# A change to a kernel

A Trainium2 kernel in Tile. Each change is traced through the code before it is run; then its result is given, and at the end why.

## The kernel

This version passes the check below. Parts that the changes do not touch are left out, as marked.

~~~python
from contextlib import ExitStack
import concourse.bass as bass
import concourse.tile as tile
from concourse import mybir
from concourse.masks import make_identity
from concourse._compat import with_exitstack
F32 = mybir.dt.float32
U32 = mybir.dt.uint32
AF = mybir.ActivationFunctionType
ALU = mybir.AluOpType
AX = mybir.AxisListType
PSUM = bass.MemoryType.PSUM
DRAM = bass.MemoryType.DRAM
P = 128
EPS = 1e-5
BLK = 16
def _layernorm(nc, small, src, dst, mhalf):
    st = small.tile([P, 6], F32, tag="st", name="st")
    nc.vector.bn_stats(st, src)
    mv = small.tile([P, 2], F32, tag="mv", name="mv")
    nc.vector.bn_aggr(mv, st)
    ve = small.tile([P, 1], F32, tag="ve", name="ve")
    nc.vector.tensor_scalar(ve, mv[:, 1:2], EPS, None, ALU.add)
    rstd = small.tile([P, 1], F32, tag="rstd", name="rstd")
    nc.gpsimd.tensor_tensor(rstd, ve, mhalf, ALU.pow)
    nc.vector.tensor_scalar(dst, src, mv[:, 0:1], rstd, ALU.subtract, ALU.mult)
def _clamp_gate(nc, pool, out, src, mul):
    sgn = pool.tile([P, src.shape[-1]], F32, tag="sgn", name="sgn")
    nc.vector.tensor_scalar(sgn, src, 0.0, 2.0 * mul, ALU.is_ge, ALU.mult)
    mag = pool.tile([P, src.shape[-1]], F32, tag="mag", name="mag")
    nc.scalar.activation(mag, src, AF.Abs)
    nc.vector.tensor_scalar(mag, mag, 0.25, None, ALU.max)
    nc.vector.scalar_tensor_tensor(out, sgn, mul, mag, ALU.subtract, ALU.mult)
def _fp4_steps(nc, work, small, src, dst, n, slope0, first):
    nb = n // BLK
    blocks = lambda t: t.rearrange("p (b k) -> p b k", k=BLK)
    spread = lambda t: t.unsqueeze(2).to_broadcast([P, nb, BLK])
    magic = float(2**21 + 1)
    t = {}
    def scales():
        am = small.tile([P, nb], F32, tag="am", name="am")
        nc.vector.tensor_reduce(am, blocks(src), AX.X, ALU.max, apply_absolute_value=True)
        sc = t["sc"] = small.tile([P, nb], F32, tag="sc", name="sc")
        nc.vector.tensor_scalar(sc, am, 1.0 / 6.0, 1e-12, ALU.mult, ALU.max)
        rs = small.tile([P, nb], F32, tag="rs", name="rs")
        nc.vector.reciprocal(rs, sc)
        xn = t["xn"] = work.tile([P, n], F32, tag="xn", name="xn")
        first.tensor_tensor(blocks(xn), blocks(src), spread(rs), ALU.mult)
    def leads():
        a = t["a"] = work.tile([P, n], F32, tag="a", name="a")
        nc.scalar.activation(a, t["xn"], AF.Abs)
        e = t["e"] = work.tile([P, n], F32, tag="e", name="e")
        nc.scalar.activation(e, a, AF.Identity, bias=slope0, scale=2.2)
    def rounds():
        a, e, xn = t.pop("a"), t.pop("e"), t["xn"]
        nc.vector.scalar_tensor_tensor(e, a, 2.0, e, ALU.add, ALU.max)
        nc.vector.tensor_scalar(e.bitcast(U32), e.bitcast(U32), 0xFFE00000, None, ALU.bitwise_and)
        nc.vector.scalar_tensor_tensor(xn, e, magic, xn, ALU.mult, ALU.add)
        nc.vector.scalar_tensor_tensor(xn, e, -magic, xn, ALU.mult, ALU.add)
    def values():
        xn = t.pop("xn")
        to = xn if dst is None else dst
        nc.gpsimd.tensor_tensor(blocks(to), blocks(xn), spread(t.pop("sc")), ALU.mult)
        return to
    return scales, leads, rounds, values
def _fp4(*args):
    for step in _fp4_steps(*args):
        step()
@with_exitstack
def mamba_then_fp4_ffn(
    ctx: ExitStack,
    tc: tile.TileContext,
    x: bass.AP,
# ... lines 74 to 87 left out
):
    nc = tc.nc
    L, DM = x.shape
    DI = w_outT.shape[0]
    FF = w_gate.shape[0]
    NS = a_log.shape[2]
    RK = w_dtT.shape[0]
    NK = DM // P
    ND = DI // P
    NF = FF // P
    T = 512
    NJ = T // P
    NC = L // T
    NH = 4
    DH = ND // NH
    GN = 2
    NG = NS // GN
    glob = ctx.enter_context(tc.tile_pool(name="glob", bufs=1))
    dram = ctx.enter_context(tc.tile_pool(name="dram", bufs=1, space=DRAM))
    small = ctx.enter_context(tc.tile_pool(name="small", bufs=4))
    ident = glob.tile([P, P], F32, tag="ident", name="ident")
    make_identity(nc, ident)
    mhalf = glob.tile([P, 1], F32, tag="mhalf", name="mhalf")
    nc.gpsimd.memset(mhalf, -0.5)
    eps = glob.tile([P, 1], F32, tag="eps", name="eps")
    nc.gpsimd.memset(eps, EPS)
    slope0 = glob.tile([P, 1], F32, tag="slope0", name="slope0")
    nc.gpsimd.memset(slope0, -1.72)
    sc = glob.tile([P, NK], F32, tag="silu_c", name="silu_c")
    mo = [dram.tile([T, DM], F32, tag=f"mo_{k}", name=f"mo_{k}") for k in range(NC)]
    wqs = {
        key: dram.tile([P, a, b], F32, tag=f"wq_{key}", name=f"wq_{key}")
        for key, a, b in (("g", NK, FF), ("u", NK, FF))
    }
    rows = dram.tile([3, DM], F32, tag="rows", name="rows")
    with ExitStack() as ma:
        wp = ma.enter_context(tc.tile_pool(name="wa", bufs=1))
        xp = ma.enter_context(tc.tile_pool(name="xp", bufs=3))
        xcp = ma.enter_context(tc.tile_pool(name="xcp", bufs=2 * ND + 4))
        zp = ma.enter_context(tc.tile_pool(name="zp", bufs=2))
        w_o = wp.tile([P, ND, DM], F32, tag="w_o", name="w_o")
        cw = wp.tile([P, ND, 4], F32, tag="cw", name="cw")
        bdt = wp.tile([P, ND], F32, tag="bdt", name="bdt")
        dsk = wp.tile([P, ND], F32, tag="dsk", name="dsk")
        na = wp.tile([P, ND, NS], F32, tag="na", name="na")
        state = wp.tile([P, ND, NS], F32, tag="state", name="state")
        tail = wp.tile([P, ND, 3], F32, tag="tail", name="tail")
        sa = wp.tile([P, NK], F32, tag="sa", name="sa")
        ca1 = wp.tile([P, NK], F32, tag="ca1", name="ca1")
        wi = ma.enter_context(tc.tile_pool(name="wi", bufs=1))
        w_in = wi.tile([P, NK, 2 * DI], F32, tag="w_in", name="w_in")
        w_xp = wi.tile([P, ND, RK + 2 * NS], F32, tag="w_xp", name="w_xp")
        w_dt = wi.tile([RK, DI], F32, tag="w_dt", name="w_dt")
        s1 = ma.enter_context(tc.tile_pool(name="s1", bufs=1))
        s2 = ma.enter_context(tc.tile_pool(name="s2", bufs=2))
        scr = ma.enter_context(tc.tile_pool(name="scr", bufs=2, space=DRAM))
        SLOT_S = NG * DH
        SLOT_C = NH * SLOT_S
        NSLOT = NC * SLOT_C
        hT, xcs, bcd, dbcs, deltas, dus, zs, ys, bct, xts, pend = ({} for _ in range(11))
        events = {}
        BEGIN, MID, GAP, END = range(4)
        def at(slot, moment, fn, *args):
            events.setdefault((slot, moment), []).append((fn, args))
        def run(slot, moment):
            for fn, args in events.pop((slot, moment), ()):
                fn(*args)
        pools = {}
        def run_all(slot):
            for moment in range(4):
                run(slot, moment)
        def mm_tile(name):
            return pools["mm"].tile([P, T], F32, tag="mm", name=name)
        def cv_tile(name):
            return pools["cv"].tile([P, T], F32, tag="cv", name=name)
        def load_x(k, j):
            xt = xp.tile([P, DM], F32, tag="x", name=f"x_{k}_{j}")
            nc.sync.dma_start(xt, x[k * T + j * P : k * T + (j + 1) * P, :])
            xts["n", k, j] = xt
        def norm_sum(k, j):
            xt = xts["n", k, j]
            su = small.tile([P, 1], F32, tag="su", name="su")
            nc.scalar.activation(xt, xt, AF.Copy, accum_out=su)
            nm = small.tile([P, 1], F32, tag="nm", name="nm")
            nc.scalar.activation(nm, su, AF.Copy, scale=-1.0 / DM)
            pend["nm", k, j] = nm
        def norm_var(k, j):
            xt, nm = xts["n", k, j], pend["nm", k, j]
            xh = s1.tile([P, DM], F32, tag="xh", name=f"xh_{k}_{j}")
            ss = small.tile([P, 1], F32, tag="ss", name="ss")
            nc.scalar.activation(xh, xt, AF.Square, bias=nm, accum_out=ss)
            ve = small.tile([P, 1], F32, tag="ve", name="ve")
            nc.scalar.activation(ve, ss, AF.Identity, bias=eps, scale=1.0 / DM)
            pend["ve", k, j] = ve
            pend["xh", k, j] = xh
        def norm_rstd(k, j):
            rstd = small.tile([P, 1], F32, tag="rstd", name="rstd")
            nc.gpsimd.tensor_tensor(rstd, pend.pop(("ve", k, j)), mhalf, ALU.pow)
            pend["rstd", k, j] = rstd
        def norm_x(k, j):
            nm, rstd = pend.pop(("nm", k, j)), pend.pop(("rstd", k, j))
            off = small.tile([P, 1], F32, tag="off", name="off")
            nc.scalar.activation(off, nm, AF.Copy, scale=rstd)
            nc.scalar.activation(
                pend["xh", k, j], xts.pop(("n", k, j)), AF.Identity, bias=off, scale=rstd
            )
        def norm_t(k, j):
            if j == 0:
                hT[k] = s2.tile([P, NK, T], F32, tag="hT", name=f"hT_{k}")
            xh = pend.pop(("xh", k, j))
            pt = cv_tile(f"pt_{k}_{j}")
            for f in range(NK):
                nc.tensor.transpose(pt[:, f * P : (f + 1) * P], xh[:, f * P : (f + 1) * P], ident)
            pend["pt", k, j] = pt
        def norm_out(k, j):
            pt = pend.pop(("pt", k, j))
            for f in range(NK):
                nc.scalar.activation(
                    hT[k][:, f, j * P : (j + 1) * P], pt[:, f * P : (f + 1) * P],
                    AF.Identity, bias=sa[:, f : f + 1], scale=ca1[:, f : f + 1],
                )
        def in_proj(k, o, ps):
            for f in range(NK):
                nc.tensor.matmul(
                    ps, lhsT=w_in[:, f, o : o + P], rhs=hT[k][:, f, :],
                    start=(f == 0), stop=(f == NK - 1),
                )
        def conv_mm(k, d):
            v = cv_tile(f"cv_{k}_{d}")
            in_proj(k, d * P, v)
            pend["v", k, d] = v
        def conv_diag(k, d):
            taps = s1.tile([P, 4, P], F32, tag="taps", name=f"taps_{k}_{d}")
            for i in range(4):
                nc.scalar.activation(taps[:, i, :], ident, AF.Copy, scale=cw[:, d, i : i + 1])
            pend["taps", k, d] = taps
        def conv_raw(k, d):
            v = pend["v", k, d]
            raw = s2.tile([P, T + 3], F32, tag="raw", name=f"raw_{k}_{d}")
            nc.scalar.activation(raw[:, 3 : T + 3], v, AF.Copy)
            nc.scalar.activation(raw[:, 0:3], tail[:, d, :], AF.Copy)
            nc.scalar.activation(tail[:, d, :], v[:, T - 3 : T], AF.Copy)
            pend["raw", k, d] = raw
        def conv_taps(k, d):
            v, raw, taps = pend["v", k, d], pend["raw", k, d], pend.pop(("taps", k, d))
            for i in range(4):
                nc.tensor.matmul(
                    v, lhsT=taps[:, i, :], rhs=raw[:, i : i + T], start=(i == 0), stop=(i == 3)
                )
        def conv_act(k, d):
            nc.scalar.activation(pend["raw", k, d][:, 0:T], pend["v", k, d], AF.Tanh)
        def conv_out(k, d):
            v, raw = pend.pop(("v", k, d)), pend.pop(("raw", k, d))
            xc = xcp.tile([P, T], F32, tag="xc", name=f"xc_{k}_{d}")
            nc.vector.scalar_tensor_tensor(xc, raw[:, 0:T], 1.0, v, ALU.add, ALU.mult)
            xcs[k, d] = xc
        def x_proj(k, half):
            if half == 0:
                pend["pb", k] = mm_tile(f"pb_{k}")
            pb = pend["pb", k]
            for d in range(half * (ND // 2), (half + 1) * (ND // 2)):
                nc.tensor.matmul(
                    pb[: RK + 2 * NS, :], lhsT=w_xp[:, d, :], rhs=xcs[k, d],
                    start=(d == 0), stop=(d == ND - 1),
                )
        def x_proj_0(k, _):
            x_proj(k, 0)
        def x_proj_1(k, _):
            x_proj(k, 1)
        def x_proj_out(k, _=None):
            pb = pend.pop(("pb", k))
            dbc = s1.tile([RK + 2 * NS, T], F32, tag="dbc", name=f"dbc_{k}")
            nc.scalar.activation(dbc, pb[: RK + 2 * NS, :], AF.Copy)
            bc = scr.tile([2 * NS, T], F32, tag="bc", name=f"bc_{k}")
            nc.sync.dma_start(bc, dbc[RK:, :])
            dbcs[k], bcd[k] = dbc, bc
        def prep_mm(k, h):
            for i in range(DH):
                d = h * DH + i
                pd = mm_tile(f"pd_{k}_{d}") if i % 2 else cv_tile(f"pd_{k}_{d}")
                nc.tensor.matmul(
                    pd, lhsT=w_dt[:, d * P : (d + 1) * P], rhs=dbcs[k][:RK, :], start=True, stop=True
                )
                pend["pd", k, d] = pd
        def prep(k, h):
            delta = s2.tile([P, DH, T], F32, tag="delta", name=f"delta_{k}_{h}")
            for i in range(DH):
                d = h * DH + i
                nc.scalar.activation(
                    delta[:, i, :], pend.pop(("pd", k, d)), AF.Softplus, bias=bdt[:, d : d + 1]
                )
            deltas[k, h] = delta
        def make_du(k, d):
            h, i = divmod(d, DH)
            du = pools["du"].tile([P, T], F32, tag="du", name=f"du_{k}_{h}_{i}")
            nc.gpsimd.tensor_tensor(du, deltas[k, h][:, i, :], xcs[k, h * DH + i], ALU.mult)
            dus[k, h, i] = du
        def z_mm(k, m):
            h, j = m // 2, m % 2 * 2
            pz = mm_tile(f"pz_{k}_{h}_{j}").rearrange("p (b n) -> p b n", b=2)
            o = DI + h * DH * P
            for b in range(2):
                t0 = (j + b) * P
                for f in range(NK):
                    nc.tensor.matmul(
                        pz[:, b, :], lhsT=hT[k][:, f, t0 : t0 + P], rhs=w_in[:, f, o : o + DH * P],
                        start=(b == 0 and f == 0), stop=(f == NK - 1), skip_group_check=True,
                    )
            pend["z", k, h, j] = pz
        def z_act(k, m):
            h, j = m // 2, m % 2 * 2
            if j == 0:
                zs[k, h] = zp.tile([P, NJ, DH * P], F32, tag="z", name=f"z_{k}_{h}")
            nc.scalar.activation(zs[k, h][:, j : j + 2, :], pend["z", k, h, j], AF.Tanh, scale=0.5)
        def z_out(k, m):
            h, j = m // 2, m % 2 * 2
            z = zs[k, h][:, j : j + 2, :]
            nc.vector.scalar_tensor_tensor(z, z, 1.0, pend.pop(("z", k, h, j)), ALU.add, ALU.mult)
        def skip_act(k, d):
            dx = s1.tile([P, T], F32, tag="dx", name=f"dx_{k}_{d}")
            nc.scalar.activation(dx, xcs[k, d], AF.Copy, scale=dsk[:, d : d + 1])
            pend["dx", k, d] = dx
        def add_y(k, h, i, src, start, stop):
            y = ys[k, h]
            for j in range(NJ):
                nc.tensor.matmul(
                    y[:, j, i * P : (i + 1) * P], lhsT=src[:, j * P : (j + 1) * P], rhs=ident,
                    start=start and j % 2 == 0, stop=stop, is_transpose=True, skip_group_check=True,
                )
        def skip(k, d):
            h, i = divmod(d, DH)
            add_y(k, h, i, pend.pop(("dx", k, d)), False, False)
        def gate(k, m):
            h, j = m // 2, m % 2 * 2
            z = zs[k, h][:, j : j + 2, :]
            nc.vector.tensor_tensor(z, z, ys[k, h][:, j : j + 2, :], ALU.mult)
        def gate_t(k, d):
            h, i = divmod(d, DH)
            pg = mm_tile(f"pgt_{k}_{h}_{i}")
            for j in range(NJ):
                nc.tensor.transpose(
                    pg[:, j * P : (j + 1) * P], zs[k, h][:, j, i * P : (i + 1) * P], ident
                )
            pend["pg", k, h, i] = pg
        def gate_out(k, d):
            h, i = divmod(d, DH)
            nc.scalar.activation(xcs[k, h * DH + i], pend.pop(("pg", k, h, i)), AF.Copy)
        def out_mm(k, j, half):
            if half == 0:
                pend["po", k, j] = mm_tile(f"po_{k}_{j}")
            for d in range(half * (ND // 2), (half + 1) * (ND // 2)):
                nc.tensor.matmul(
                    pend["po", k, j], lhsT=xcs[k, d][:, j * P : (j + 1) * P], rhs=w_o[:, d, :],
                    start=(d == 0), stop=(d == ND - 1),
                )
        def out_0(k, j):
            out_mm(k, j, 0)
        def out_1(k, j):
            out_mm(k, j, 1)
        def out_keep(k, j):
            po = xp.tile([P, DM], F32, tag="x", name=f"po_{k}_{j}")
            nc.scalar.activation(po, pend.pop(("po", k, j)), AF.Copy)
            nc.sync.dma_start(mo[k][j * P : (j + 1) * P, :], po)
        FAR = (1, 3, 5, 9, 11, 13)
        LATER = (7, 7, 5, 10, 5, 16, 6, 3, 11, 8, 8, 8, 7, 9, 3, 3)
        def where(slot):
            k, r = divmod(slot, SLOT_C)
            h, r = divmod(r, SLOT_S)
            g, i = divmod(r, DH)
            return k, h, g, i
        def load_bc(n):
            k, h, g, _ = where(n * DH)
            for b, pool in enumerate((pools["b"], pools["c"])):
                t = pool.tile([P, GN, T], F32, tag="bc", name=f"bc{b}_{n}")
                src = bcd[k][b * NS + g * GN : b * NS + (g + 1) * GN, :]
                nc.sync.dma_start(t, src.partition_broadcast(P))
                bct[n, b] = t
        def make_db(slot):
            k, h, g, i = where(slot)
            db = pools["db"].tile([P, GN, T], F32, tag="db", name=f"db_{slot}")
            nc.gpsimd.tensor_tensor(
                db, bct[slot // DH, 0], dus[k, h, i].unsqueeze(1).to_broadcast([P, GN, T]), ALU.mult
            )
            pend["db", slot] = db
        def make_da(slot, q):
            k, h, g, i = where(slot)
            d, n = h * DH + i, g * GN + q
            if q == 0:
                pend["da", slot] = pools["da"].tile([P, GN, T], F32, tag="da", name=f"da_{slot}")
            nc.scalar.activation(
                pend["da", slot][:, q, :], deltas[k, h][:, i, :], AF.Exp, scale=na[:, d, n : n + 1]
            )
        def add_up(slot, hc):
            k, h, g, i = where(slot)
            if g == 0 and i == 0:
                ys[k, h] = pools["y"].tile([P, NJ, DH * P], F32, tag="y", name=f"y_{k}_{h}")
            for q in range(GN):
                add_y(k, h, i, hc[:, q, :], g == 0 and i == 0 and q == 0, g == NG - 1 and q == GN - 1)
        def unit(slot):
            k, h, g, i = where(slot)
            d = h * DH + i
            r = slot % SLOT_S
            far = r in FAR
            db = pend.pop(("db", slot))
            da = hs = pend.pop(("da", slot))
            to = pools["h"].tile([P, GN, T], F32, tag="hp", name=f"hp_{slot}") if far else hs
            if ("carry", slot - 1) in pend:
                nc.scalar.activation(*pend.pop(("carry", slot - 1)), AF.Copy)
            for q in range(GN):
                n = g * GN + q
                nc.vector.tensor_tensor_scan(
                    to[:, q, :], da[:, q, :], db[:, q, :], state[:, d, n : n + 1],
                    ALU.mult, ALU.add,
                )
            if slot + 1 < NSLOT:
                make_da(slot + 1, 0)
            carry = state[:, d, g * GN : (g + 1) * GN]
            run(slot, MID)
            if slot + 1 < NSLOT:
                make_da(slot + 1, 1)
            run(slot, GAP)
            if slot + 2 < NSLOT:
                make_db(slot + 2)
            c_rows = bct[slot // DH, 1]
            if far:
                nc.gpsimd.tensor_copy(carry, to[:, :, T - 1])
                nc.gpsimd.tensor_tensor(to, to, c_rows, ALU.mult)
                add = slot, to
            else:
                hc = pools["h"].tile([P, GN, T], F32, tag="hc", name=f"hc_{slot}")
                if r + 1 in FAR:
                    pend["carry", slot] = carry, hs[:, :, T - 1]
                else:
                    nc.vector.tensor_copy(carry, hs[:, :, T - 1])
                nc.vector.tensor_tensor(hc, hs, c_rows, ALU.mult)
                add = slot, hc
            if LATER[r] < 4:
                add_up(*add)
            else:
                at(slot + LATER[r] // 4, LATER[r] % 4, add_up, *add)
            if i == DH - 1:
                del bct[slot // DH, 0], bct[slot // DH, 1]
            run(slot, END)
        TABLE = {
# ... lines 432 to 471 left out
        steps = {
            "norm": (load_x, norm_sum, norm_var, norm_rstd, norm_x, norm_t, norm_out),
            "conv": (conv_mm, conv_raw, conv_diag, conv_taps, conv_act, conv_out),
            "x_proj": (x_proj_0, x_proj_1, x_proj_out),
            "prep": (prep_mm, prep),
            "du": (make_du,),
# ... lines 478 to 497 left out
        with tc.tile_pool(name="modp", bufs=1, side="right") as mp, tc.tile_pool(
            name="rawp", bufs=3, side="right"
        ) as rp, tc.tile_pool(name="qp", bufs=2, side="right") as qp, tc.tile_pool(
            name="xnp", bufs=3, side="right"
        ) as xnp, tc.tile_pool(name="qsm", bufs=3, side="right") as qsm, tc.tile_pool(
            name="p1", bufs=1, space=PSUM
        ) as p1, tc.tile_pool(name="p2", bufs=2, space=PSUM) as p2, tc.tile_pool(
            name="p3", bufs=3, space=PSUM
        ) as p3:
            pools.update(mm=p2, cv=p3)
            halves = {}
            def on(h, fn, *args):
                halves.setdefault(h, []).append((fn, args))
            class Work:
                @staticmethod
                def tile(shape, dtype, tag, name):
                    full = (xnp if tag == "xn" else qp).tile([P, 2 * DM], dtype, tag=tag, name=name)
                    return full[:, : shape[1]]
            cc = mp.tile([P, NK], F32, tag="cc", name="cc")
# ... lines 517 to 522 left out
            def fetch(m):
                if m >= len(items):
                    return
                _, src, r, nr = items[m]
                raw = rp.tile([P, 2 * DM], F32, tag="raw", name=f"wraw_{m}")[:, : nr * DM]
                nc.sync.dma_start(
                    raw.rearrange("p (b n) -> p b n", b=nr),
                    src[r * P : (r + nr) * P, :].rearrange("(b p) n -> p b n", p=P),
                )
                state_of[m] = _fp4_steps(
                    nc, Work, qsm, raw, None, raw.shape[1], slope0, nc.gpsimd
                )
            def step(m, n):
                state_of[m, n] = state_of[m][n]()
            def turn(m):
                q = state_of.pop((m, 3))
                state_of[m, "pt"] = pts = []
                for b in range(items[m][3]):
                    pt = p2.tile([P, NK, P], F32, tag="pt", name=f"pt_{m}_{b}")
                    for f in range(NK):
                        o = b * DM + f * P
                        nc.tensor.transpose(pt[:, f, :], q[:, o : o + P], ident)
                    pts.append(pt)
            def keep(m):
                key, _, r, _ = items[m]
                for b, pt in enumerate(state_of.pop((m, "pt"))):
                    wt = qp.tile([P, NK, P], F32, tag="wt", name=f"wt_{m}_{b}")
                    nc.scalar.activation(wt, pt, AF.Copy)
                    nc.sync.dma_start(wqs[key][:, :, (r + b) * P : (r + b + 1) * P], wt)
            gates = {}
            def mod_fetch(idx, b):
                wm = mp.tile([P, 2, DM], F32, tag="wm", name=f"wm_{idx}_{b}")
                nc.sync.dma_start(
                    wm,
                    wmod[b * 2 * P : (b + 1) * 2 * P, idx * DM : (idx + 1) * DM].rearrange(
                        "(k p) n -> p k n", p=P
                    ),
                )
                state_of["mod"] = wm
            def mod_mm(idx, b):
                wm = state_of.pop("mod")
                if b == 0:
                    gates[idx] = mm_tile(f"mod_{idx}")
                for k in range(2):
                    nc.tensor.matmul(
                        gates[idx], lhsT=scb[:, 2 * b + k, :], rhs=wm[:, k, :],
                        start=(b == 0 and k == 0), stop=(b == 1 and k == 1),
                    )
            def mod_row(idx):
                row = mp.tile([P, DM], F32, tag="row", name=f"row{idx}")[0:1, :]
                nc.vector.tensor_scalar(row, gates.pop(idx)[0:1, :], float(idx - 3), None, ALU.add)
                nc.sync.dma_start(rows[idx - 3 : idx - 2, :], row)
            def gate_row():
                nc.sync.dma_start(rows[2:3, :], gates["b"][0:1, :])
            def mod_gate(idx, key, mul):
                gates[key] = mp.tile([P, DM], F32, tag={"a": "gate", "b": "row"}[key], name=f"gate_{key}")
                _clamp_gate(nc, mp, gates[key], gates.pop(idx), mul)
            def gate_wo(d):
                nc.gpsimd.tensor_tensor(w_o[:, d, :], w_o[:, d, :], gates["a"], ALU.mult)
            wm = [w_o[:, idx * NK : (idx + 1) * NK, :] for idx in range(2)]
            pc2 = p1.tile([P, 2, NK], F32, tag="pc", name="pc")
            def shift_scale(idx):
                pc = pc2[:, idx, :]
                for f in range(NK):
                    for k in range(NK):
                        nc.tensor.matmul(
                            pc[:, f : f + 1], lhsT=wm[idx][:, k, f * P : (f + 1) * P],
                            rhs=sc[:, k : k + 1], start=(k == 0), stop=(k == NK - 1),
                        )
            def shift_scale_out():
                nc.vector.tensor_copy(sa, pc2[:, 0, :])
                nc.vector.tensor_scalar(ca1, pc2[:, 1, :], 1.0, None, ALU.add)
            def load_wm(idx):
                nc.sync.dma_start(
                    wm[idx], wmod[:, idx * DM : (idx + 1) * DM].rearrange("(k p) n -> p k n", p=P)
                )
            def load_wo():
                nc.sync.dma_start(w_o, w_outT.rearrange("(k p) n -> p k n", p=P))
            def load_rest():
                nc.sync.dma_start(w_xp, w_xpT.rearrange("(k p) n -> p k n", p=P))
                nc.sync.dma_start(w_dt, w_dtT)
                nc.sync.dma_start(bdt, b_dt)
                nc.sync.dma_start(dsk, d_skip)
            def load_z():
                nc.sync.dma_start(
                    w_in[:, :, DI:], w_inT[:, DI:].rearrange("(k p) n -> p k n", p=P)
                )
            def neg_a():
                nc.vector.tensor_scalar(cw, cw, 0.5, None, ALU.mult)
                nc.scalar.activation(na, na, AF.Exp)
                nc.vector.tensor_scalar(na, na, -1.0, None, ALU.mult)
            load_x(0, 0)
            load_wm(0)
# ... lines 616 to 618 left out
            fetch(0)
            nc.sync.dma_start(w_in[:, :, :DI], w_inT[:, :DI].rearrange("(k p) n -> p k n", p=P))
            nc.sync.dma_start(cw, w_conv)
            fetch(1)
            nc.sync.dma_start(na, a_log)
            th = mp.tile([P, NK], F32, tag="th", name="th")
            nc.scalar.activation(th, cc, AF.Tanh, scale=0.5)
            nc.vector.tensor_scalar(cc, cc, 0.5, None, ALU.mult)
            nc.vector.scalar_tensor_tensor(sc, th, 1.0, cc, ALU.add, ALU.mult)
            nc.gpsimd.memset(state, 0.0)
            nc.gpsimd.memset(tail, 0.0)
            norm_sum(0, 0)
            norm_var(0, 0)
# ... lines 632 to 634 left out
            scb = mp.tile([P, NK, P], F32, tag="scb", name="scb")
            nc.vector.tensor_copy(scb, sc.unsqueeze(2).to_broadcast([P, NK, P]))
            NI = len(items)
            for m in range(NI):
                on(2 * m, fetch, m + 2)
                on(2 * m, step, m, 0)
                on(2 * m + 1, step, m, 1)
                on(2 * m + 3, step, m, 2)
                on(2 * m + 4, step, m, 3)
                on(2 * m + 5, turn, m)
                on(2 * m + 6, keep, m)
            for j in range(1, NJ):
                for fn in (norm_sum, norm_var, norm_rstd, norm_x):
                    on(j - 1, fn, 0, j)
                on(j - 1, norm_t, 0, j) if j < NJ - 1 else on(6, norm_t, 0, j)
            on(0, load_x, 0, NJ - 1)
            on(0, shift_scale, 0)
            on(1, shift_scale, 1)
            on(4, neg_a)
            on(4, shift_scale_out)
            for j in range(NJ):
                on(5 if j < NJ - 1 else 6, norm_out, 0, j)
            on(7, load_wo)
            on(8, load_rest)
# ... lines 659 to 669 left out
            on(29, x_proj_out, 0)
            for n, idx in enumerate((2, 5, 3, 4)):
                h = 8 + 6 * n
                for b in range(2):
# ... lines 674 to 682 left out
            for slot in range(-21, -4):
                on(max(12, 33 + slot) if slot < -6 else 30, run_all, slot)
            for h in range(max(halves) + 1):
                for fn, args in halves.pop(h, ()):
                    fn(*args)
        own = dict(reuse_waits="tile")
        with ExitStack() as sa_:
            for name, bufs in (("du", 2 * DH), ("b", 3), ("c", 3), ("db", 3), ("h", 2)):
                pools[name] = sa_.enter_context(
                    tc.tile_pool(name=f"{name}p", bufs=bufs, side="right", **own)
                )
            for name, bufs in (("mm", 1), ("y", 1), ("cv", 1)):
                pools[name] = ma.enter_context(
                    tc.tile_pool(name=f"p{name}", bufs=bufs, space=PSUM, **own)
                )
            pools["da"] = sa_.enter_context(tc.tile_pool(name="pda", bufs=2, space=PSUM, **own))
            last = max(events)[0]
            for slot in range(-4, NSLOT):
                run(slot, BEGIN)
                if slot == -4:
# ... lines 703 to 709 left out
                if slot >= 0:
                    if slot % DH == 0 and slot // DH + 2 < NSLOT // DH:
                        load_bc(slot // DH + 2)
                    unit(slot)
                else:
                    for moment in (MID, GAP, END):
                        run(slot, moment)
        order.close()
        wq = ctx.enter_context(tc.tile_pool(name="wq", bufs=1, side="right", **own))
        wg = wq.tile([P, NK, FF], F32, tag="wg", name="wg")
        wu = wq.tile([P, NK, FF], F32, tag="wu", name="wu")
        sb = wq.tile([P, DM], F32, tag="sb", name="sb")
        cb1 = wq.tile([P, DM], F32, tag="cb1", name="cb1")
        NCH = [(o, min(512, FF - o)) for o in range(0, FF, 512)]
        nc.sync.dma_start(sb, rows[0:1, :].partition_broadcast(P))
        nc.sync.dma_start(cb1, rows[1:2, :].partition_broadcast(P))
        for o, w in NCH:
            for t, key in ((wg, "g"), (wu, "u")):
                nc.sync.dma_start(t[:, :, o : o + w], wqs[key][:, :, o : o + w])
        def normed(t, io, work, small_work, dst):
            xt = io.tile([P, DM], F32, tag="x1", name=f"x1_{t}")
            nc.sync.dma_start(xt, mo[t // NJ][t % NJ * P : (t % NJ + 1) * P, :])
            h2 = work.tile([P, DM], F32, tag="h2", name=f"h2_{t}")
            nc.sync.dma_start(h2, x[t * P : (t + 1) * P, :])
            nc.gpsimd.tensor_tensor(xt, xt, h2, ALU.add)
            _layernorm(nc, small, xt, h2, mhalf)
            nc.gpsimd.tensor_tensor(h2, h2, cb1, ALU.mult)
            nc.gpsimd.tensor_tensor(h2, h2, sb, ALU.add)
            *steps, values = _fp4_steps(nc, work, small_work, h2, dst, DM, slope0, nc.vector)
            for step in steps:
                step()
            return xt, values()
        hd = ctx.enter_context(tc.tile_pool(name="hd", bufs=1, side="right", **own))
        nxt = normed(0, hd, hd, hd, None)
        for slot in range(NSLOT, last + 1):
            run_all(slot)
    with ExitStack() as fa:
        wq2 = fa.enter_context(tc.tile_pool(name="wq2", bufs=1, **own))
        wd = wq2.tile([P, NF, DM], F32, tag="wd", name="wd")
        gb = wq2.tile([P, DM], F32, tag="gb", name="gb")
        nc.sync.dma_start(gb, rows[2:3, :].partition_broadcast(P))
        wide = fa.enter_context(tc.tile_pool(name="wide", bufs=2, **own))
        work = fa.enter_context(tc.tile_pool(name="fwork", bufs=2, **own))
        fsm = fa.enter_context(tc.tile_pool(name="fsm", bufs=3, **own))
        io = fa.enter_context(tc.tile_pool(name="fio", bufs=NK + 1, **own))
        pdn = fa.enter_context(tc.tile_pool(name="pdn", bufs=2, space=PSUM, **own))
        pgu = fa.enter_context(tc.tile_pool(name="pgu", bufs=2, space=PSUM, **own))
        ptp = fa.enter_context(tc.tile_pool(name="ptp", bufs=2, space=PSUM, **own))
        def transposed(src, nblk, put):
            for b0 in range(0, nblk, 4):
                nb = min(4, nblk - b0)
                pt = ptp.tile([P, 4, P], F32, tag="mm", name="pt")
                for b in range(nb):
                    nc.tensor.transpose(pt[:, b, :], src[:, (b0 + b) * P : (b0 + b + 1) * P], ident)
                put(b0, nb, pt)
        def quantize_down(r):
            raw = wide.tile([P, FF], F32, tag="wraw", name=f"wraw_{r}")
            nc.sync.dma_start(raw, w_down[r * P : (r + 1) * P, :])
            _fp4(nc, work, fsm, raw, raw, FF, slope0, nc.vector)
            return raw
        def turn_down(r, q):
            transposed(q, NF, lambda b0, nb, pt: nc.vector.tensor_tensor(
                wd[:, b0 : b0 + nb, r * P : (r + 1) * P], pt[:, :nb, :],
                gb[:, r * P : (r + 1) * P].unsqueeze(1).to_broadcast([P, nb, P]), ALU.mult))
        NT = L // P
        def head(t):
            q = work.tile([P, DM], F32, tag="xq", name=f"xq_{t}")
            return normed(t, io, work, fsm, q)
        def up(t, q):
            qT = work.tile([P, NK, P], F32, tag="xqT", name=f"xqT_{t}")
            transposed(q, NK, lambda b0, nb, pt: nc.scalar.activation(
                qT[:, b0 : b0 + nb, :], pt[:, :nb, :], AF.Copy))
            hb = wide.tile([P, FF], F32, tag="h", name=f"h_{t}")
            for o, w in NCH:
                pg = pgu.tile([P, 512], F32, tag="pg", name=f"pg_{t}_{o}")
                pu = pgu.tile([P, 512], F32, tag="pu", name=f"pu_{t}_{o}")
                for ps, wt in ((pg, wg), (pu, wu)):
                    for k in range(NK):
                        nc.tensor.matmul(
                            ps[:, :w], lhsT=qT[:, k, :], rhs=wt[:, k, o : o + w],
                            start=(k == 0), stop=(k == NK - 1),
                        )
                g = wide.tile([P, 512], F32, tag="g", name=f"g_{t}_{o}")
                nc.scalar.activation(g[:, :w], pg[:, :w], AF.Silu)
                nc.vector.tensor_tensor(hb[:, o : o + w], g[:, :w], pu[:, :w], ALU.mult)
            hq = wide.tile([P, FF], F32, tag="q", name=f"hq_{t}", bufs=NK + 1)
            _fp4(nc, work, fsm, hb, hq, FF, slope0, nc.vector)
            return hq
        def down(t, xt, hq):
            hT = wide.tile([P, NF, P], F32, tag="hqT", name=f"hqT_{t}")
            transposed(hq, NF, lambda b0, nb, pt: nc.scalar.activation(
                hT[:, b0 : b0 + nb, :], pt[:, :nb, :], AF.Copy))
            po = pdn.tile([P, DM], F32, tag="po", name=f"po2_{t}")
            for f in range(NF):
                nc.tensor.matmul(
                    po, lhsT=hT[:, f, :], rhs=wd[:, f, :], start=(f == 0), stop=(f == NF - 1)
                )
            nc.vector.tensor_tensor(xt, xt, po, ALU.add)
            nc.sync.dma_start(out[t * P : (t + 1) * P, :], xt)
        late, rows_d = [], {}
        for t in range(NT):
            xt, q = nxt
            if t + 1 < NT:
                nxt = head(t + 1)
            late.append((t, xt, up(t, q)))
            if t < NK:
                rows_d[t] = quantize_down(t)
            if 0 < t <= NK:
                turn_down(t - 1, rows_d.pop(t - 1))
            if t >= NK:
                for _ in range(min(2, len(late) - 1)):
                    down(*late.pop(0))
        for args in late:
            down(*args)
def kernel(**inputs):
    import numpy as _np
    import concourse.bacc as _bacc
    import concourse.tile as _tile
    from concourse import mybir as _mybir
    from concourse.bass_utils import run_bass_kernel_spmd as _run
    a = {k[3:]: _np.asarray(v) for k, v in inputs.items()}
    x = a["attn_x"]
    cols = lambda v: v.reshape((-1, 128) + v.shape[1:]).swapaxes(0, 1)
    laid = {
        "x": x[0],
        "w_inT": a["attn_W_in"].T,
        "w_conv": cols(a["attn_W_conv"][:, 0, :]),
        "w_xpT": a["attn_W_xproj"].T,
        "w_dtT": a["attn_W_dt"].T,
        "b_dt": cols(a["attn_b_dt"]),
        "a_log": cols(a["attn_A_log"]),
        "d_skip": cols(a["attn_D"]),
        "w_outT": a["attn_W_out"].T,
        "w_gate": a["ffn_w_gate"],
        "w_up": a["ffn_w_up"],
        "w_down": a["ffn_w_down"],
        "c": cols(a["c"][0]),
        "wmod": a["wmod"],
    }
    nc = _bacc.Bacc("TRN2", target_bir_lowering=False, num_devices=1)
    arrays, args = {}, []
    for name, v in laid.items():
        v = _np.ascontiguousarray(v)
        arrays[f"in_{name}_dram"] = v
        args.append(nc.dram_tensor(f"in_{name}_dram", v.shape, _mybir.dt.from_np(v.dtype), kind="ExternalInput").ap())
    args.append(nc.dram_tensor("out_0_dram", laid["x"].shape, _mybir.dt.from_np(_np.dtype("float32")), kind="ExternalOutput").ap())
    with _tile.TileContext(nc) as tc:
        mamba_then_fp4_ffn(tc, *args)
    r = _run(nc, [arrays], core_ids=[0])
    return r.results[0]["out_0_dram"].reshape(x.shape)
~~~

## The check

Each version is built for the chip and then run in the instruction-level simulator with its race detector on. The run must end, and the outputs must be finite and agree with the reference within bounds. A version can fail by a data race, a semaphore race, a deadlock, NaN or inf, wrong values, a read of memory that it has not written, or a refusal by the build. The simulator fills memory that was never written with NaN and refuses most reads of bytes that still belong to an earlier tile. Tile gives a tile its slot at its first write; tiles of one tag take their slots in the order in which the code first writes them, while other ready work may be reordered; a deadlock over slots is found when the kernel is built.

## Change 1, to the kernel above

~~~diff
--- before.py
+++ after.py
@@ -31,7 +31,7 @@
     nc.scalar.activation(mag, src, AF.Abs)
     nc.vector.tensor_scalar(mag, mag, 0.25, None, ALU.max)
     nc.vector.scalar_tensor_tensor(out, sgn, mul, mag, ALU.subtract, ALU.mult)
-def _fp4_steps(nc, work, small, src, dst, n, slope0, first):
+def _fp4_steps(nc, work, small, src, dst, n, slope0, first, mul=None):
     nb = n // BLK
     blocks = lambda t: t.rearrange("p (b k) -> p b k", k=BLK)
     spread = lambda t: t.unsqueeze(2).to_broadcast([P, nb, BLK])
@@ -44,6 +44,8 @@
         nc.vector.tensor_scalar(sc, am, 1.0 / 6.0, 1e-12, ALU.mult, ALU.max)
         rs = small.tile([P, nb], F32, tag="rs", name="rs")
         nc.vector.reciprocal(rs, sc)
+        if mul is not None:
+            nc.vector.tensor_scalar(sc, sc, mul, None, ALU.mult)
         xn = t["xn"] = work.tile([P, n], F32, tag="xn", name="xn")
         first.tensor_tensor(blocks(xn), blocks(src), spread(rs), ALU.mult)
     def leads():
@@ -347,7 +349,8 @@
         def out_keep(k, j):
             po = xp.tile([P, DM], F32, tag="x", name=f"po_{k}_{j}")
             nc.scalar.activation(po, pend.pop(("po", k, j)), AF.Copy)
-            nc.sync.dma_start(mo[k][j * P : (j + 1) * P, :], po)
+            queue = nc.scalar if k == NC - 1 else nc.sync
+            queue.dma_start(mo[k][j * P : (j + 1) * P, :], po)
         FAR = (1, 3, 5, 9, 11, 13)
         LATER = (7, 7, 5, 10, 5, 16, 6, 3, 11, 8, 8, 8, 7, 9, 3, 3)
         def where(slot):
@@ -714,47 +717,57 @@
                 else:
                     for moment in (MID, GAP, END):
                         run(slot, moment)
+        for slot in range(NSLOT, last + 1):
+            run_all(slot)
         order.close()
-        wq = ctx.enter_context(tc.tile_pool(name="wq", bufs=1, side="right", **own))
+    with ExitStack() as fa:
+        def pool(name, bufs, **kw):
+            return fa.enter_context(tc.tile_pool(name=name, bufs=bufs, **own, **kw))
+        FPB = 3
+        PARTS = [(f, min(FPB, NF - f)) for f in range(0, NF, FPB)]
+        wq2 = pool("wq2", 1)
+        wd = wq2.tile([P, NF, DM], F32, tag="wd", name="wd")
+        gc = wq2.tile([P, NK], F32, tag="gc", name="gc")
+        hTp = pool("hTp", len(PARTS) + 1)
+        wide = pool("wide", 1)
+        work = pool("fwork", 1)
+        io = pool("fio", 2 * NJ + 2)
+        xqp = pool("xqp", 2)
+        fsm = pool("fsm", 2)
+        wq = pool("wq", 1, side="right")
+        pdn = pool("pdn", 2, space=PSUM)
+        pgu = pool("pgu", 2, space=PSUM)
+        ptp = pool("ptp", 2, space=PSUM)
         wg = wq.tile([P, NK, FF], F32, tag="wg", name="wg")
         wu = wq.tile([P, NK, FF], F32, tag="wu", name="wu")
         sb = wq.tile([P, DM], F32, tag="sb", name="sb")
         cb1 = wq.tile([P, DM], F32, tag="cb1", name="cb1")
-        NCH = [(o, min(512, FF - o)) for o in range(0, FF, 512)]
-        nc.sync.dma_start(sb, rows[0:1, :].partition_broadcast(P))
-        nc.sync.dma_start(cb1, rows[1:2, :].partition_broadcast(P))
-        for o, w in NCH:
-            for t, key in ((wg, "g"), (wu, "u")):
-                nc.sync.dma_start(t[:, :, o : o + w], wqs[key][:, :, o : o + w])
-        def normed(t, io, work, small_work, dst):
+        class Wide:
+            def __init__(self, pool, n, two):
+                self.pool, self.n, self.two = pool, n, two
+            def tile(self, shape, dtype, tag, name):
+                bufs = 2 if tag in self.two else 1
+                t = self.pool.tile([P, self.n], dtype, tag=tag, name=name, bufs=bufs)
+                return t[:, : shape[1]]
+        rows_work = Wide(wide, FPB * T, ("xn",))
+        head_work = Wide(work, DM, ("xn", "e"))
+        xts2, xqT, hTs, todo = {}, {}, {}, []
+        def load(t):
             xt = io.tile([P, DM], F32, tag="x1", name=f"x1_{t}")
             nc.sync.dma_start(xt, mo[t // NJ][t % NJ * P : (t % NJ + 1) * P, :])
-            h2 = work.tile([P, DM], F32, tag="h2", name=f"h2_{t}")
+            h2 = work.tile([P, DM], F32, tag="h2", name=f"h2_{t}", bufs=2)
             nc.sync.dma_start(h2, x[t * P : (t + 1) * P, :])
+            xts2[t] = xt, h2
+        def head(t):
+            xt, h2 = xts2[t]
             nc.gpsimd.tensor_tensor(xt, xt, h2, ALU.add)
             _layernorm(nc, small, xt, h2, mhalf)
             nc.gpsimd.tensor_tensor(h2, h2, cb1, ALU.mult)
             nc.gpsimd.tensor_tensor(h2, h2, sb, ALU.add)
-            *steps, values = _fp4_steps(nc, work, small_work, h2, dst, DM, slope0, nc.vector)
+            *steps, values = _fp4_steps(nc, head_work, fsm, h2, None, DM, slope0, nc.vector)
             for step in steps:
                 step()
-            return xt, values()
-        hd = ctx.enter_context(tc.tile_pool(name="hd", bufs=1, side="right", **own))
-        nxt = normed(0, hd, hd, hd, None)
-        for slot in range(NSLOT, last + 1):
-            run_all(slot)
-    with ExitStack() as fa:
-        wq2 = fa.enter_context(tc.tile_pool(name="wq2", bufs=1, **own))
-        wd = wq2.tile([P, NF, DM], F32, tag="wd", name="wd")
-        gb = wq2.tile([P, DM], F32, tag="gb", name="gb")
-        nc.sync.dma_start(gb, rows[2:3, :].partition_broadcast(P))
-        wide = fa.enter_context(tc.tile_pool(name="wide", bufs=2, **own))
-        work = fa.enter_context(tc.tile_pool(name="fwork", bufs=2, **own))
-        fsm = fa.enter_context(tc.tile_pool(name="fsm", bufs=3, **own))
-        io = fa.enter_context(tc.tile_pool(name="fio", bufs=NK + 1, **own))
-        pdn = fa.enter_context(tc.tile_pool(name="pdn", bufs=2, space=PSUM, **own))
-        pgu = fa.enter_context(tc.tile_pool(name="pgu", bufs=2, space=PSUM, **own))
-        ptp = fa.enter_context(tc.tile_pool(name="ptp", bufs=2, space=PSUM, **own))
+            xts2[t] = xt, values()
         def transposed(src, nblk, put):
             for b0 in range(0, nblk, 4):
                 nb = min(4, nblk - b0)
@@ -762,65 +775,98 @@
                 for b in range(nb):
                     nc.tensor.transpose(pt[:, b, :], src[:, (b0 + b) * P : (b0 + b + 1) * P], ident)
                 put(b0, nb, pt)
+        def turn(t):
+            n, j = divmod(t, NJ)
+            if j == 0:
+                xqT[n] = xqp.tile([P, NK, T], F32, tag="xqT", name=f"xqT_{n}")
+            xt, q = xts2[t]
+            transposed(q, NK, lambda b0, nb, pt: nc.scalar.activation(
+                xqT[n][:, b0 : b0 + nb, j * P : (j + 1) * P], pt[:, :nb, :], AF.Copy))
+            xts2[t] = xt
         def quantize_down(r):
-            raw = wide.tile([P, FF], F32, tag="wraw", name=f"wraw_{r}")
+            raw = wide.tile([P, FPB * T], F32, tag="ht", name=f"wraw_{r}", bufs=2)[:, :FF]
             nc.sync.dma_start(raw, w_down[r * P : (r + 1) * P, :])
-            _fp4(nc, work, fsm, raw, raw, FF, slope0, nc.vector)
-            return raw
-        def turn_down(r, q):
-            transposed(q, NF, lambda b0, nb, pt: nc.vector.tensor_tensor(
-                wd[:, b0 : b0 + nb, r * P : (r + 1) * P], pt[:, :nb, :],
-                gb[:, r * P : (r + 1) * P].unsqueeze(1).to_broadcast([P, nb, P]), ALU.mult))
-        NT = L // P
-        def head(t):
-            q = work.tile([P, DM], F32, tag="xq", name=f"xq_{t}")
-            return normed(t, io, work, fsm, q)
-        def up(t, q):
-            qT = work.tile([P, NK, P], F32, tag="xqT", name=f"xqT_{t}")
-            transposed(q, NK, lambda b0, nb, pt: nc.scalar.activation(
-                qT[:, b0 : b0 + nb, :], pt[:, :nb, :], AF.Copy))
-            hb = wide.tile([P, FF], F32, tag="h", name=f"h_{t}")
-            for o, w in NCH:
-                pg = pgu.tile([P, 512], F32, tag="pg", name=f"pg_{t}_{o}")
-                pu = pgu.tile([P, 512], F32, tag="pu", name=f"pu_{t}_{o}")
-                for ps, wt in ((pg, wg), (pu, wu)):
-                    for k in range(NK):
-                        nc.tensor.matmul(
-                            ps[:, :w], lhsT=qT[:, k, :], rhs=wt[:, k, o : o + w],
-                            start=(k == 0), stop=(k == NK - 1),
-                        )
-                g = wide.tile([P, 512], F32, tag="g", name=f"g_{t}_{o}")
-                nc.scalar.activation(g[:, :w], pg[:, :w], AF.Silu)
-                nc.vector.tensor_tensor(hb[:, o : o + w], g[:, :w], pu[:, :w], ALU.mult)
-            hq = wide.tile([P, FF], F32, tag="q", name=f"hq_{t}", bufs=NK + 1)
-            _fp4(nc, work, fsm, hb, hq, FF, slope0, nc.vector)
-            return hq
-        def down(t, xt, hq):
-            hT = wide.tile([P, NF, P], F32, tag="hqT", name=f"hqT_{t}")
-            transposed(hq, NF, lambda b0, nb, pt: nc.scalar.activation(
-                hT[:, b0 : b0 + nb, :], pt[:, :nb, :], AF.Copy))
+            *steps, values = _fp4_steps(
+                nc, rows_work, fsm, raw, None, FF, slope0, nc.gpsimd, gc[:, r : r + 1]
+            )
+            for step in steps:
+                step()
+            transposed(values(), NF, lambda b0, nb, pt: nc.scalar.activation(
+                wd[:, b0 : b0 + nb, r * P : (r + 1) * P], pt[:, :nb, :], AF.Copy))
+        def up(n, f, ht, i):
+            pg = pgu.tile([P, T], F32, tag="pg", name=f"pg_{n}_{f}")
+            pu = pgu.tile([P, T], F32, tag="pu", name=f"pu_{n}_{f}")
+            for ps, wt in ((pg, wg), (pu, wu)):
+                for k in range(NK):
+                    nc.tensor.matmul(
+                        ps, lhsT=wt[:, k, f * P : (f + 1) * P], rhs=xqT[n][:, k, :],
+                        start=(k == 0), stop=(k == NK - 1),
+                    )
+            g = wide.tile([P, T], F32, tag="g", name=f"g_{n}_{f}", bufs=3)
+            nc.scalar.activation(g, pg, AF.Silu)
+            nc.vector.tensor_tensor(g, g, pu, ALU.mult)
+            nc.vector.transpose(ht[:, i * T : (i + 1) * T], g)
+        def quantize(n, c, ht):
+            w = PARTS[c][1] * T
+            *steps, values = _fp4_steps(nc, rows_work, fsm, ht[:, :w], None, w, slope0, nc.vector)
+            def back():
+                xn = values()
+                hT = hTs[n, c] = hTp.tile([P, FPB * T], F32, tag="hT", name=f"hT_{n}_{c}")
+                nc.vector.transpose(hT[:, :w], xn)
+            return [*steps, back]
+        def down(n, j):
+            t = n * NJ + j
             po = pdn.tile([P, DM], F32, tag="po", name=f"po2_{t}")
-            for f in range(NF):
-                nc.tensor.matmul(
-                    po, lhsT=hT[:, f, :], rhs=wd[:, f, :], start=(f == 0), stop=(f == NF - 1)
-                )
+            for c, (f0, nb) in enumerate(PARTS):
+                for i in range(nb):
+                    o = i * T + j * P
+                    nc.tensor.matmul(
+                        po, lhsT=hTs[n, c][:, o : o + P], rhs=wd[:, f0 + i, :],
+                        start=(f0 + i == 0), stop=(f0 + i == NF - 1),
+                    )
+            xt = xts2.pop(t)
             nc.vector.tensor_tensor(xt, xt, po, ALU.add)
             nc.sync.dma_start(out[t * P : (t + 1) * P, :], xt)
-        late, rows_d = [], {}
-        for t in range(NT):
-            xt, q = nxt
-            if t + 1 < NT:
-                nxt = head(t + 1)
-            late.append((t, xt, up(t, q)))
-            if t < NK:
-                rows_d[t] = quantize_down(t)
-            if 0 < t <= NK:
-                turn_down(t - 1, rows_d.pop(t - 1))
-            if t >= NK:
-                for _ in range(min(2, len(late) - 1)):
-                    down(*late.pop(0))
-        for args in late:
-            down(*args)
+        nc.sync.dma_start(sb, rows[0:1, :].partition_broadcast(P))
+        nc.sync.dma_start(cb1, rows[1:2, :].partition_broadcast(P))
+        for t in range(NJ):
+            load(t)
+            head(t)
+        for f0, nb in PARTS:
+            for t, key in ((wg, "g"), (wu, "u")):
+                cols = slice(f0 * P, (f0 + nb) * P)
+                nc.sync.dma_start(t[:, :, cols], wqs[key][:, :, cols])
+        nc.sync.dma_start(gc, rows[2:3, :].rearrange("o (r p) -> p (o r)", p=P))
+        for t in range(NJ):
+            turn(t)
+        NQ = L // T
+        for n in range(NQ):
+            for c, (f0, nb) in enumerate(PARTS):
+                ht = wide.tile([P, FPB * T], F32, tag="ht", name=f"ht_{n}_{c}", bufs=2)
+                for i in range(nb):
+                    up(n, f0 + i, ht, i)
+                    for step in todo[: 2 if i == nb - 1 else 1]:
+                        step()
+                    del todo[: 2 if i == nb - 1 else 1]
+                todo += quantize(n, c, ht)
+                if n == 0:
+                    quantize_down(c)
+                if n + 1 < NQ and c < 2:
+                    for j in (2 * c, 2 * c + 1):
+                        load((n + 1) * NJ + j)
+                        head((n + 1) * NJ + j)
+                if n + 1 < NQ and c >= 2:
+                    for j in (2 * c - 4, 2 * c - 3):
+                        turn((n + 1) * NJ + j)
+                if n > 0 and c == 0:
+                    while todo and len(todo) > 4:
+                        todo.pop(0)()
+                    for j in range(NJ):
+                        down(n - 1, j)
+        for step in todo:
+            step()
+        for j in range(NJ):
+            down(NQ - 1, j)
 def kernel(**inputs):
     import numpy as _np
     import concourse.bacc as _bacc
~~~

### Trace

1. The hunks in order.
- `_fp4_steps` gains `mul`: an in-place multiply of tag `sc` after `rs` is taken.
- `out_keep` moves its store to `nc.scalar` for `k == NC - 1`; it touches `mo` and tag `x`.
- The leftover `run_all(slot)` loop moves ahead of `order.close()`. The early `normed(0, ...)` with pool `hd`, and its overlap, go.
- All FFN pools are reopened: `wq2, hTp, wide, fwork, fio, xqp, fsm, wq, pdn, pgu, ptp`. `gb` becomes the column tile `gc`.
- `Wide` gives `xn` two slots in `rows_work` (`a`, `e` one each). In `head_work` it gives `xn` and `e` two, `a` one.
- `normed` splits into `load` and `head`; `turn` fills `xqT[n]`.
- `quantize_down` takes tag `ht` and scales by `gc`. `up` computes with FF on partitions, then does a DVE transpose. `quantize` defers four steps; `down` reads `hTs`.
- The driver loop is new: `todo`, `PARTS`, per-chunk heads and turns.

2. Sizes. `pz` with `b=2` over `T = 512` gives `DH*P = 256`, so ND = 8. `pt` in `norm_t` holds NK*P columns of a 512-column tile, and `wm` takes NK of ND/2 blocks twice, so NK = 4 and DM = 512. `quantize_down(c)` must cover r = 0..3, so PARTS has four entries and NF is 10 to 12; the ragged `NCH` suggests NF = 11, FF = 1408. PARTS is then (0,3),(3,3),(6,3),(9,2). L is not printed; the multi-chunk mixer (`NC`, `state`, `tail`) and `NK + 1` late tiles indicate several chunks of 512.

3. `mul` hunk. Does the multiplied `sc` spoil the reciprocal? `nc.vector.reciprocal(rs, sc)` stands earlier in the code, and the write to `sc` is a write after read that Tile tracks. `values` then multiplies by sc·gate. The rows of `w_down[r*P...]` are output columns, and `gc[p, r] = rows[2, r*P+p]`, so the gate lands on the right row. `[P,1]` fp32 is a legal pointer scalar. The `gc` load has 4-byte runs; the Trainium skill's DMA page calls this one descriptor per element, 512 here, slow but legal. Whether the builder wants a permission for it is not shown.

4. `out_keep` on the scalar queue. The reader `load(t)` runs on sync. `mo` is a DRAM tile, so the RAW edge is Tile's. All `run_all` calls now stand before the first `load`, so every `mo[k]` write precedes its read in code. Closed.

5. Layout of `up`. `lhsT=wt[:, k, f*P:...]` with `rhs=xqT[n][:, k, :]` gives [FF 128, tokens 512], one bank. The Trainium skill's VectorE page says that DVE transposes 32×32 blocks independently. So partition 32a+r, column 32b+c of `ht` holds FF row 32a+c of token 32b+r. Sixteen adjacent columns are sixteen adjacent FF values of one token, which is the block `_fp4_steps` needs. `back` transposes again and restores [FF, token]. `down` takes `o = i*T + j*P`, 128 tokens, against `wd[:, f0+i, :]`. Values agree.

6. Space. PSUM: pdn 2, pgu 2+2, ptp 2 = 8 banks. SBUF at NF = 11: wg+wu 45056, sb+cb1 4096, wd 22528, hT 30720, wide 43008 (ht, xn 12288 each; a, e 6144 each; g 6144), fwork 14336, fio 20480, xqp 16384, fsm 2304, together 198912 bytes. With ident and the small tiles it stays near 201 KB of about 212,800. Fits.

7. `todo` by hand. n=0, c=0 leaves Q00 = [s,l,r,b]. c=1 runs s, l, then r and b. c=2 does the same for Q01. c=3 has two blocks: s, then l and r; b is left, and Q03 makes five. n=1, c=0 runs b, s, l, r, leaving b03; with Q10 that is five, and `while len(todo) > 4` pops b03. Then `down(0, j)` finds `hTs[0, 0..3]` all defined. The last trip flushes `todo`. No missing name.

8. Slots of `x1`: at n=1, c=0 tiles 0..9 are live, ten of ten; tiles 0..3 end in `down(0, j)` before `load(10)`. `hT`: four plus one, enough. `ht`: `ht_0_1` follows `wraw_0`; `ht_0_0` ends at s00, which needs nothing of `ht_0_1`. Closed.

9. Head tag `xn`, two slots. `dst` is None, so `values()` returns `xn` itself, and it lives until `turn(t)`. Prologue: `head(0)`..`head(3)` stand before `turn(0)`. Does `head(2)` block for ever? It waits for `turn(0)`, whose `pt` is first of tag `mm` in `ptp` and which needs only `xn` of tile 0. It may be reordered ahead, so the prologue drains.

10. The same question for n=0. c=0 writes head xn 4 and 5. c=1 calls `head(6)`, `head(7)`. xn 6 needs the slot of xn 4, freed only by `turn(4)`, which is called at c=2 (`j = 2*c - 4`). Tag order in `ptp`: at c=2, `if n == 0: quantize_down(c)` stands before `turn`, so the `pt` tiles of `quantize_down(2)` are first written before that of `turn(4)`.

11. Can `quantize_down(2)` finish while `head(6)` waits? It shares `fsm`, two slots per tag, with the heads. The `sc` order is: head 6, head 7, Q01 (its s step in c=2), down 2. Head 6's `sc` is read by its `values`, after xn 6 exists; head 7's `sc` likewise waits on xn 7. These two fill both `sc` slots. Q01's `sc` cannot be written, and down 2's comes after it. Without `sc` there is no `values()` of down 2 and no first write of its `pt`.

12. The circle: xn 6 waits for `turn(4)`; `turn(4)`'s `pt` waits in tag order for down 2's `pt`; down 2 waits for an `sc` slot; that slot waits for head 6's `values`, which waits for xn 6. Could reordering break it? Each edge is a data read, a full tag or first-write order within a tag, none of which reordering changes. It needs only n+1 < NQ, that is L ≥ 1024, and does not depend on NF being 11. For n ≥ 1 `quantize_down` is absent and `turn` depends on no `fsm` tile, so the circle belongs to n=0.

13. Weighing: arithmetic, names, banks and space hold. The slot cycle among head `xn`, `fsm` `sc` and `ptp` `mm` stands on every schedule and would be found at build. The remaining doubts are the unprinted L and the 4-byte-run load of `gc`. The forecast is a deadlock over slots.

Verdict before the run: it deadlocks (chance of passing: 10 in 100).

### Result

The version deadlocked.

~~~text
DeadlockException: Deadlock detected!
Tile x1_10_31373 (needed by I-31374, InstDMACopy from kernel.py::757) is waiting for a slot of tag 'x1' of pool 'fio' (bufs=10); all of that tag's slots are held by x1_0_30441, x1_1_30474, x1_2_30507, x1_3_30540, x1_4_30687, x1_5_30720, x1_6_30852, x1_7_30885, x1_8_31186, x1_9_31219.
Tile h2_8_31188 (needed by I-31189, InstDMACopy from kernel.py::759) is waiting for a slot of tag 'h2' of pool 'fwork' (bufs=2); all of that tag's slots are held by h2_6_30854, h2_7_30887.
Tile xn_30874 (needed by I-30875, InstTensorTensor from kernel.py::50) is waiting for a slot of tag 'xn' (without tag= or offset=, a tile's tag is its name) of pool 'fwork' (bufs=2); all of that tag's slots are held by xn_30709, xn_30742.
Tile wraw_2_30980 (needed by I-30981, InstDMACopy from kernel.py::788) is waiting for a slot of tag 'ht' of pool 'wide' (bufs=2); all of that tag's slots are held by ht_0_1_30753, ht_0_2_30918.
Tile sc_30935 (needed by I-30936, InstTensorScalarPtr from kernel.py::44) is waiting for a slot of tag 'sc' (without tag= or offset=, a tile's tag is its name) of pool 'fsm' (bufs=2); all of that tag's slots are held by sc_30870, sc_30903.
If the tiles on a line above must be live at the same time, raise bufs= for their tag or give some of them another tag.
  line 902, in kernel: with _tile.TileContext(nc) as tc:
~~~

## Trying a fix

Step 12 found this circle. Head 6's `xn_30874` waits on heads 4 and 5 (`xn_30709`, `xn_30742`), while `sc_30870` and `sc_30903` block `sc_30935`; the `x1`, `h2` and `ht` lines follow. Repair: turns 4 and 5 must precede head 6, which costs no space.

~~~diff
--- before.py
+++ after.py
@@ -852,11 +852,11 @@
                 if n == 0:
                     quantize_down(c)
+                if n + 1 < NQ and 1 <= c < 3:
+                    for j in (2 * c - 2, 2 * c - 1):
+                        turn((n + 1) * NJ + j)
                 if n + 1 < NQ and c < 2:
                     for j in (2 * c, 2 * c + 1):
                         load((n + 1) * NJ + j)
                         head((n + 1) * NJ + j)
-                if n + 1 < NQ and c >= 2:
-                    for j in (2 * c - 4, 2 * c - 3):
-                        turn((n + 1) * NJ + j)
                 if n > 0 and c == 0:
                     while todo and len(todo) > 4:
~~~

Heads 4 and 5 run at c=0, their turns at c=1 before heads 6 and 7, whose turns follow at c=2. In code order every `xn`, `sc`, `ht` and `x1` slot of the driver loop is then released before its next use, and `xqT` keeps two live tiles. Space is unchanged. The prologue still relies on reordering, but the message shows it drained. What the deadlock may still hide is a race or a wrong value in the new transposed layout. Chance of passing: 80 in 100.

The patched version passed the check.

The run confirms the moved turns for the check; the patched version was not run on a chip. The patch cures the fault and gives up one chunk of distance between heads and turns. "turns 4 and 5 must precede head 6" is false: a third and fourth `xn` slot in `head_work` is another place (not run). "the `x1`, `h2` and `ht` lines follow" is false of `ht`: `wraw_2` stands in the ring.

## Why change 1 failed

The edge that step 12 and the try miss is the `ht` slot.

- The load of `quantize_down(2)` needs the slot of `ht_0_1`, which ends with the `scales` step of its own `quantize`.
- That step waits for `sc`, so the third `quantize_down` stops at its load, before it asks for an `sc` slot.
- Its transposes are therefore never written, and those of `turn(4)` come after them in tag `mm`.

The rule is first-write order within a tag, stated with the check; the message states the full tags but lists no `mm` wait.

Before the change, `head` passed its own tile of tag `xq` as `dst`, so `values` freed the `xn` slot inside the head. `raw` had its own tag `wraw`, too.

The patched version removes the ring by having `turn(4)` and `turn(5)` stand before `head(6)` and before `quantize_down(2)`. The shared `ht` tag stays and did no harm there.

On a chip. The build stops while the instructions are being ordered, so no program exists and nothing reaches a chip.

The trace in hindsight. The forecast was right. Steps 10 to 12 decided it: late `turn(4)`, `mm` order, and `sc` held by heads 6 and 7. The message confirms the full `xn` and `sc` tags; the `mm` order comes from the code.

Step 8 is false where it ends the `ht` check with "Closed": it tested only `ht_0_0`. So in step 12 "down 2 waits for an `sc` slot" misses its earlier stop.

Recounted, step 6's 198912 bytes and step 7's five steps hold. NF = 11 in steps 2 and 6 was inferred. The result settles the doubt about L: `x1_10` exists, so there are at least three chunks. The `gc` load stands unchanged in the patched version, which passed. Step 9's prologue also stands unchanged there.

To carry over. When a tile is returned in its work slot and freed by a later call, check that this call can run before the head that needs the slot. It may stand earlier in the code, or, outside a `manual_schedule` region, it may stand later if nothing that it waits for, by data, slots, first-write order or otherwise, waits for that head. The prologue is the second case: `turn(0)` stands after `head(2)` and still runs. Follow every shared tag (`mm`, `sc`, `ht`) of the work written between the two.
